# A change to a kernel

A Trainium2 kernel in raw Bass. Each change is traced through the code before it is run; then its result is given, and at the end why.

## The inputs

From the reference program:

~~~python
kernel_name = 'mk_gnn_resnorm_d4_gnn_r8_66ef4c'
~~~

The reference program's inputs, by name, type and shape:

~~~text
x: float32 [6250, 128]
src: int32 [100000]
dst: int32 [100000]
edge_type_32: int32 [100000]
edge_weight: float32 [100000]
L0_gnn_W_lin: float32 [128, 128]
L0_gnn_b_lin: float32 [128]
L0_gnn_W_att: float32 [256, 4]
L0_gnn_b_att: float32 [4]
L1_gnn_W1: float32 [128, 128]
L1_gnn_b1: float32 [128]
L1_gnn_W2: float32 [128, 128]
L1_gnn_b2: float32 [128]
L2_gnn_W_r: float32 [32, 128, 128]
L2_gnn_Wq_w: float32 [128, 128]
L2_gnn_Wq_b: float32 [128]
L2_gnn_Wk_w: float32 [384, 128]
L2_gnn_Wk_b: float32 [128]
L2_gnn_rule_emb: float32 [100, 128]
L2_gnn_bias: float32 [128]
L2_gnn_ln_gamma: float32 [128]
L2_gnn_ln_beta: float32 [128]
L2_gnn_rule_ids: int32 [4]
L3_gnn_W: float32 [128, 128]
L3_gnn_a_src: float32 [128]
L3_gnn_a_dst: float32 [128]
L3_gnn_bias: float32 [128]
~~~

## The kernel

This version passes the check below. Parts that the changes do not touch are left out, as marked.

~~~python
from contextlib import ExitStack
import concourse.bass as bass
from concourse import mybir
P = 128
D = 128
N_NODES = 6250
N_EDGES = 100000
HEADS = 4
TYPES = 32
RULES = 4
NB = 50
NP = P * NB
NREAL = N_NODES // NB
NC = 784
EP = P * NC
# ... lines 16 to 18 left out
KRING = 6
STEPS = NC // (2 * U)
PAD_NODE = NP - 1
WIDE = 1024
# ... lines 23 to 31 left out
ROW0 = D + 3 * HEADS
# ... lines 33 to 37 left out
I32 = mybir.dt.int32
AX = mybir.AxisListType.X
class Space:
    def __init__(self, nc, name):
        self.nc, self.name, self.ctx, self.sems = nc, name, ExitStack(), []
# ... lines 43 to 50 left out
    def sb(self, name, shape, dt=F32):
        return self.ctx.enter_context(self.nc.sbuf_tensor(f"{self.name}_{name}", shape, dt))
    def ps(self, name, shape, dt=F32):
        return self.ctx.enter_context(self.nc.psum_tensor(f"{self.name}_{name}", shape, dt))
    def sem(self, name):
        self.sems.append(self.nc.alloc_semaphore(f"{self.name}_{name}"))
        return self.sems[-1]
    def block(self):
        return self.nc.Block()
# ... lines 60 to 64 left out
    eng.nop(nofuse=True)
class Chain:
    def __init__(self, eng, sem):
        self.eng, self.sem, self.n, self.step, self.per, self.k = eng, sem, 0, None, 0, 0
# ... lines 69 to 74 left out
    def add(self, ins):
        ins.then_inc(self.sem, 1)
        if self.step is None:
            self.n += 1
        else:
            self.k += 1
    def value(self, back=0):
        return self.n - back if self.step is None else self.step * self.per + (self.n + self.k - back)
    def until(self, back=0, alone=False):
# ... lines 84 to 91 left out
def bc_last(ap, n):
    return ap.unsqueeze(2).to_broadcast([ap.shape[0], ap.shape[1], n])
# ... lines 94 to 103 left out
    half = block // 2
# ... lines 105 to 126 left out
    def __init__(self, nc, s, g, keys, pay=None):
        self.nc, self.g, self.keys, self.pay = nc, g, keys, pay
        self.turn = [s.ps(f"turn{q}", [P, 4, P]) for q in range(2)]
# ... lines 130 to 189 left out
        for at, (kind, _, _) in enumerate(self.steps):
# ... lines 191 to 216 left out
        half = WIDE // 2
        for at, (kind, _, _) in enumerate(self.steps):
# ... lines 219 to 238 left out
        self.nc, self.g, self.raw, self.turns = nc, g, raw, turns
        self.hi, self.lo = s.sb(name + "hib", [P, NC], BF16), s.sb(name + "lob", [P, NC], BF16)
# ... lines 241 to 279 left out
def sort_by_source(nc, g, a, wide, keys, rows, sjn, raw, count_src, count_dst, src_s, at_dst):
    W8 = D + 2 * HEADS
    groups = [list(range(b, min(b + 3, NB))) for b in range(0, NB, 3)]
    with Space(nc, "sa") as s:
# ... lines 284 to 286 left out
        tmp = s.sb("tmp", [P, WIDE], I32)
        bits = s.sb("bits", [P, 8], I32)
        back = s.sb("back", [P, NC], I32)
# ... lines 290 to 294 left out
        net = Network(nc, s, g, keys)
        cleared, zeroed, counted = s.sem("cleared"), s.sem("zeroed"), s.sem("counted")
        fkey = s.sb("fkey", [P, NC])
        hi, lo = s.sb("hi", [P, NC]), s.sb("lo", [P, NC])
        tallies = [Tally(nc, s, g, name, raw[:, k], net.turns) for k, name in enumerate(("s", "t"))]
        ready, io, vs, filled = s.sem("ready"), s.sem("io"), s.sem("vs"), s.sem("filled")
        edges, plain, nodes, weights, other, padded = (s.sem(n) for n in ("edges", "plain", "nodes", "weights", "other", "padded"))
        set_up, w_ready, b_ready, scored = s.sem("setup"), s.sem("wready"), s.sem("bready"), s.sem("scored")
        tpd, xt, pmd, taken, compact = (s.sem(n) for n in ("tpd", "xt", "pmd", "taken", "compact"))
# ... lines 304 to 306 left out
        with s.block() as block:
# ... lines 308 to 419 left out
            def _(sp):
# ... lines 421 to 452 left out
                sp.dma_start(by_nodes(g.scores0), sjn).then_inc(sjs, 16)
                sp.dma_start(by_nodes(g.scores_i), rows[:, :, D:D + HEADS]).then_inc(sis, 16)
                sp.wait_ge(net.ranked, net.per * net.stages - net.late)
                sp.dma_start(g.sorted_a.rearrange("(p j) -> p j", j=WIDE), keys[net.result][0:ROWS, :].bitcast(I32)).then_inc(kept, 16)
                sp.wait_ge(kept, 16)
                sp.dma_start(back[:], g.sorted_a.rearrange("(p j) -> p j", j=NC)).then_inc(fetched, 16)
# ... lines 459 to 462 left out
                sp.wait_ge(filled, 16 * sum(-(-NC * n // (U * QROW)) for _, n in zs))
def spread_terms(nc, table, order, rows, k, sent):
# ... lines 465 to 472 stand in the diff
        net = Network(nc, s, g, keys, pay)
        vs, ready, kept, fetched, filled = (s.sem(n) for n in ("vs", "ready", "kept", "fetched", "filled"))
        fkey = s.sb("fkey", [P, NC])
        hi, lo = s.sb("hi", [P, NC]), s.sb("lo", [P, NC])
        off = s.ps("off", [P, 2])
        pos = [Positions(nc, s, g, f"p{k}", counts[k], starts[k], off[:, k:k + 1]) for k in range(2)]
# ... lines 479 to 486 stand in the diff
                nc.gpsimd.iota(nid_i[:], pattern=[[1, NB]], base=EP, channel_multiplier=NB).then_inc(numbered, 1)
                run.first_term(pool)
                fetch_columns(nc, g, at_dst, sj, got, 0)
                pool.wait_ge(placed, 1)
                spread_terms(nc, g.spread_s, orders[0], rows, 0, sent[0])
# ... lines 492 to 497 stand in the diff
                chain = Chain(eng, vs)
# ... lines 499 to 502 left out
                v.memset(g.src[:, NC:], 0.0).then_inc(ready, 1)
# ... lines 504 to 517 left out
                net.on_vector(eng, place)
                eng.wait_ge(fetched, 16 * 2)
                chain(v.tensor_scalar(part, back, (1 << MID) - 1, None, ALU.bitwise_and))
                chain(v.tensor_copy(g.src[:, 0:NC], part))
                chain(v.tensor_scalar(part, back, MID, TYPES - 1, ALU.logical_shift_right, ALU.bitwise_and))
                chain(v.tensor_copy(g.type[:], part))
# ... lines 524 to 542 stand in the diff
                run.on_scalar(act, 0)
# ... lines 544 to 549 stand in the diff
                sp.dma_start(g.prefix[EP:EP + 1, :], g.zero[0:1, 0:D]).then_inc(rowed, 16)
                sp.dma_start(g.prefix[EP + 1:, :].rearrange("(p c) f -> p (c f)", c=STRANDS), g.zero[:, 0:STRANDS * D]).then_inc(rowed, 16)
                sp.dma_start(g.prefix3[EP:EP + 1, :], nothing[:]).then_inc(rowed, 16)
                sp.dma_start(g.prefix3[EP + 1:, :], g.zero[:, 0:W3]).then_inc(rowed, 16)
                sp.dma_start(g.stats[EP:EP + 1, :], g.zero[0:1, 0:8]).then_inc(rowed, 16)
                sp.dma_start(g.stats[EP + 1:, :], g.zero[:, 0:8]).then_inc(rowed, 16)
                flat = g.spread_q[0:EP, :].rearrange("(p j) w -> p (j w)", j=NC)
                for i in range(NC // U):
# ... lines 558 to 563 stand in the diff
                sp.dma_start(g.sorted_w.rearrange("(p j) -> p j", j=WIDE), pay[net.result][0:ROWS, :]).then_inc(kept, 16)
                sp.wait_ge(kept, 16 * 2)
                sp.dma_start(back, g.sorted_d.rearrange("(p j) -> p j", j=NC)).then_inc(fetched, 16)
# ... lines 567 to 569 left out
                sp.wait_ge(fetched, 16 * 2)
                stats = g.stats[0:EP].rearrange("(p j) w -> p j w", j=NC)
# ... lines 572 to 578 stand in the diff
        self.full = s.sb(name + "full", [P, P])
        self.some = s.sb(name + "some", [P, NB])
        self.lead_i = s.sb(name + "leadi", [P, 1], I32)
        if by_strand:
            self.strand_i = s.sb(name + "strandi", [P, STRANDS], I32)
            self.strand_full = s.sb(name + "strandfull", [P, STRANDS * P])
        self.end_i = s.sb(name + "endi", [P, NB], I32)
        self.start_i = s.sb(name + "starti", [P, NB], I32)
WIDTH, RING, ACCS = 16, 6, 2
BATCHES = [(lo, lo + WIDTH) for lo in range(0, NC - WIDTH, WIDTH)] + [(NC - WIDTH, NC - WIDTH // 2), (NC - WIDTH // 2, NC)]
class Aside:
# ... lines 590 to 593 left out
    def on_vector(self, eng, chain, k):
        pass
    def on_scalar(self, act, k):
        pass
    def on_pool(self, pool, k):
        pass
    def on_tensor(self, pe, k):
        pass
def halved(hot):
    return [hot[:, 0:NB // 2], hot[:, NB // 2:NB]]
class Picks:
    def __init__(self, nc, s, g, nodes, hot, columns):
        self.nc, self.g, self.nodes, self.hot, self.columns = nc, g, nodes, hot, columns
# ... lines 607 to 622 left out
        for i, (lo, hi) in enumerate(self.parts):
# ... lines 624 to 642 left out
        for i, (lo, hi) in enumerate(self.parts):
# ... lines 644 to 649 left out
    def on_scalar(self, act, k, slot, weighed):
# ... lines 651 to 653 left out
        if k >= RING:
            act.wait_ge(weighed, k - RING + 1)
        self.nc.scalar.copy(slot, self.found[:]).then_inc(self.placed, 1)
# ... lines 657 to 663 stand in the diff
        aside.psum(s)
        ys, us, es, weighed, summed = s.sem("ys"), s.sem("us"), s.sem("es"), s.sem("weighed"), s.sem("summed")
        indexed = s.sem("indexed")
        got = [s.sem(f"got{r}") for r in range(RING)]
        stored = [s.sem(f"sto{r}") for r in range(ACCS)]
# ... lines 669 to 676 left out
        with s.block() as block:
# ... lines 678 to 706 left out
            def _(pe):
                for k in range(len(BATCHES)):
                    picks.on_tensor(pe, k)
                    aside.on_tensor(pe, k)
# ... lines 711 to 728 left out
            def _(sp):
# ... lines 730 to 733 left out
                for r in range(ACCS):
                    sp.wait_ge(stored[r], 16 * len(range(r, len(BATCHES), ACCS)))
class Online3:
    wide = D + 2
    def __init__(self, sd, ends):
        self.sd, self.ends = sd, ends
    def end(self, last):
        self.v.tensor_copy(self.ends, last[:, D:D + 2])
    def __call__(self, nc, s, us, es, weighed, order, rows, msg, acc):
        self.nc, self.us, self.es, self.acc = nc, us, es, acc
        self.rows, self.msg, self.v, self.order, self.weighed = rows, msg, nc.vector, order, weighed
        self.gap = s.sb("gap", [P, NC])
# ... lines 746 to 762 stand in the diff
        chain(v.tensor_tensor_scan(most, gap, e, self.most[:, lo:lo + 1], ALU.add, ALU.max))
        chain.add(v.tensor_tensor(d[:, 1], e, most, ALU.subtract))
# ... lines 765 to 777 stand in the diff
TURNS = [(lo, lo + ABREAST) for lo in range(0, STRIDE - ABREAST, ABREAST)] + [(STRIDE - ABREAST, STRIDE - ABREAST // 2), (STRIDE - ABREAST // 2, STRIDE)]
def strands(ap, lo, hi):
# ... lines 780 to 784 left out
def sum_strands(nc, name, g, order, table, prefix, width, weigh, aside, spot=None):
    with Space(nc, name) as s:
        rows = s.sb("rows", [P, RING, WIDTH, width])
        msg = s.sb("msg", [P, WIDTH, D])
        acc = s.sb("acc", [P, ACCS, WIDTH, D])
        keep, kept = s.ps("keep", [P, STRIDE, STRANDS]), s.ps("kept", [P, STRANDS, D])
        idx = s.sb("idx", [P, NC], I32)
        aside.psum(s)
        ys, us, es, weighed, summed = s.sem("ys"), s.sem("us"), s.sem("es"), s.sem("weighed"), s.sem("summed")
        indexed = s.sem("indexed")
        got = [s.sem(f"got{r}") for r in range(RING)]
        stored = [s.sem(f"sto{r}") for r in range(ACCS)]
        w = weigh(nc, s, us, es, weighed, rows, msg)
        full = sum(hi - lo == ABREAST for lo, hi in TURNS)
# ... lines 799 to 840 left out
            def _(pe):
                for k in range(len(TURNS)):
                    if picks:
                        picks.on_tensor(pe, k)
                    aside.on_tensor(pe, k)
# ... lines 846 to 878 left out
    def on_scalar(self, act, k, n):
        pass
    def __init__(self, weight):
        self.weight = weight
    def __call__(self, nc, s, us, es, weighed, rows, msg):
        self.rows, self.msg, self.v, self.weighed = rows, msg, nc.vector, weighed
# ... lines 885 to 890 left out
        rows, msg = by_strand(self.rows[:, k % RING, 0:n, 0:D]), by_strand(self.msg[:, 0:n])
        factor, half = self.factors[:, lo:hi].rearrange("p j c -> p c j"), STRANDS // 2
# ... lines 893 to 896 left out
class Attended0(Weighed):
    def __init__(self, sj):
        self.sj = sj
    def __call__(self, nc, s, us, es, weighed, rows, msg):
        self.nc, self.us, self.es = nc, us, es
        self.a = s.sb("a", [P, 2, WIDTH, HEADS])
        self.b = s.sb("b", [P, 2, WIDTH, HEADS])
        self.share = s.ps("share", [P, 2, WIDTH, HEADS])
        self.rows, self.msg, self.v, self.weighed = rows, msg, nc.vector, weighed
        return self
    def weigh(self, eng, chain, k, lo, hi):
        n = STRANDS * (hi - lo)
        v, a, b, rows, half = self.v, self.a[:, k % 2, 0:n], self.b[:, k % 2, 0:n], self.rows[:, k % RING, 0:n], n // 2
        sj = self.sj.rearrange("p w (c j) -> p c j w", c=STRANDS)[:, :, lo:hi]
# ... lines 911 to 913 left out
        eng.wait_ge(self.es, k + 1)
        share = self.share[:, k % 2, 0:n]
# ... lines 916 to 919 left out
        chain.add(weigh(slice(0, half)))
        weigh(slice(half, n)).then_inc(self.weighed, 1)
        chain.until()
        eng.wait_ge(self.weighed, k + 1)
    def on_scalar(self, eng, k, n):
# ... lines 925 to 934 stand in the diff
        v.tensor_reduce(self.full[:], strands(keep, 0, STRIDE), AX, ALU.min).then_inc(self.gone, 1)
        for c in range(STRANDS):
            lo, hi = c * STRIDE, (c + 1) * STRIDE
            chain.add(v.memset(run[:, lo:lo + 1], float(lo)))
            chain.add(v.tensor_tensor_scan(run[:, lo + 1:hi], keep[:, lo + 1:hi], keep[:, lo + 1:hi], 1.0, ALU.mult, ALU.min))
# ... lines 940 to 949 left out
    def on_tensor(self, pe):
        pe.wait_ge(self.gone, 1)
        for c in range(STRANDS):
            mm = self.nc.tensor.matmul(self.ps[:, :, c], self.full[:, c:c + 1].to_broadcast([P, P]), self.g.ident[:], start=True, stop=True)
        mm.then_inc(self.spread, 1)
# ... lines 955 to 959 left out
            def _(sp):
                for dst, src in pairs:
                    sp.dma_start(dst, src).then_inc(ld, 16)
                sp.wait_ge(ld, 16 * len(pairs))
# ... lines 964 to 969 left out
def by_nodes(table):
    return table.rearrange("(p b) w -> p b w", b=NB)
GROUP = 4
GROUPS = [list(range(b, min(b + GROUP, NB))) for b in range(0, NB, GROUP)]
# ... lines 974 to 976 left out
def span(group):
    return slice(group[0], group[-1] + 1)
class Completion:
    def __init__(self, nc, s, g, order, prefix, width, ps):
        self.nc, self.g, self.order, self.prefix = nc, g, order, prefix
        self.ps, self.row, self.shifted = ps, s.sb("leadrow", [P, width]), s.sb("shifted", [P, P])
        self.turned, self.moved, self.back = s.sem("cturned"), s.sem("cmoved"), s.sem("cback")
        self.lead, self.fixed, self.sent, self.cleared = s.sem("clead"), s.sem("cfixed"), s.sem("csent"), s.sem("ccleared")
    def on_pool(self, pool):
        where = self.order.lead_i
        self.nc.gpsimd.indirect_dma_start(out=self.row[:], out_offset=None, in_=self.prefix,
                                          in_offset=bass.IndirectOffsetOnAxis(ap=where[:, 0:1], axis=0)).then_inc(self.lead, 16)
        pool.wait_ge(self.fixed, 1)
        self.nc.gpsimd.indirect_dma_start(out=self.prefix, out_offset=bass.IndirectOffsetOnAxis(ap=where[:, 0:1], axis=0),
                                          in_=self.row[:], in_offset=None).then_inc(self.sent, 16)
        pool.wait_ge(self.sent, 16)
    def on_tensor(self, pe):
        self.nc.tensor.transpose(self.ps[:, 0], self.g.tail[:, 0], self.g.ident[:]).then_inc(self.turned, 1)
        pe.wait_ge(self.moved, 1)
        self.nc.tensor.transpose(self.ps[:, 1], self.shifted[:], self.g.ident[:]).then_inc(self.back, 1)
# ... lines 997 to 1006 left out
    def __init__(self, nc, s, g, order, prefix, ps, back):
        self.nc, self.g, self.order, self.prefix = nc, g, order, prefix
        self.ps, self.back, self.row, self.shifted = ps, back, s.sb("leadrow", [P, STRANDS, D]), s.sb("shifted", [P, P, STRANDS])
        self.turned, self.moved, self.returned = s.sem("cturned"), s.sem("cmoved"), s.sem("cback")
        self.lead, self.fixed, self.sent, self.cleared = s.sem("clead"), s.sem("cfixed"), s.sem("csent"), s.sem("ccleared")
# ... lines 1012 to 1023 left out
        ps = self.ps.rearrange("p u q -> p (u q)").rearrange("p (q c) -> p q c", c=STRANDS)
# ... lines 1025 to 1033 left out
        shifted, ps = self.shifted[:].rearrange("p q c -> p (q c)"), self.ps.rearrange("p u q -> p (u q)")
# ... lines 1035 to 1044 left out
    def __init__(self, nc, s, g, name):
        self.nc, self.g = nc, g
        self.m, self.r = s.sb(name + "m", [P, NB]), s.sb(name + "r", [P, NB])
        self.sq = s.sb(name + "sq", [P, GROUP, D])
        self.asked, self.squared, self.rooted = s.sem(name + "asked"), s.sem(name + "squared"), s.sem(name + "rooted")
# ... lines 1050 to 1064 left out
    def on_scalar(self, act, k, y):
        self.square(act, k, y)
        self.root(act, k, k)
    def apply(self, eng, chain, k, out, y, done, root=None):
# ... lines 1069 to 1074 left out
    for k, group in enumerate(GROUPS):
# ... lines 1076 to 1079 left out
    def __init__(self, nc, s, g, rows, some):
        self.nc, self.g, self.xl, self.some = nc, g, rows[:, :, 0:D], some
        self.none, self.part = s.sb("none", [P, NB]), s.sb("xlpart", [P, GROUP, D])
# ... lines 1083 to 1096 left out
        vs, normed, stored = s.sem("vs"), s.sem("normed"), s.sem("stored")
        got = [s.sem(f"got{k}") for k in range(len(GROUPS))]
        with s.block() as block:
            @block.gpsimd
            def _(pool):
                done.on_pool(pool)
                fetch_groups(nc, g.prefix, O.dst, agg, got)
            @block.tensor
            def _(pe):
                done.on_tensor(pe)
# ... lines 1107 to 1121 left out
            def _(act):
                for k, group in enumerate(GROUPS):
                    norm.on_scalar(act, k, agg[:, span(group)])
            @block.sync
            def _(sp):
                for group in GROUPS:
                    sp.wait_ge(normed, group[-1] + 1)
                    sp.dma_start(by_nodes(g.table1)[:, span(group)], g.x[:, span(group)]).then_inc(stored, 16)
                sp.wait_ge(stored, 16 * len(GROUPS))
# ... lines 1131 to 1136 left out
        self.ids, self.rows = s.sb("ids", [RULES, 1], I32), s.sb("rows", [RULES, D])
# ... lines 1138 to 1140 left out
        self.ld, self.got, self.avg, self.m1, self.a1, self.m2, self.a2, self.m3 = (
            s.sem(n) for n in ("ld", "tgot", "avg", "m1", "a1", "m2", "a2", "m3"))
    def psum(self, s):
        bank, n = s.ps("p", [P, 2 * P + 3 * (TYPES + RULES)]), TYPES + RULES
# ... lines 1145 to 1157 left out
        for dst, src in loads:
            act.dma_start(dst, src).then_inc(self.ld, 16)
    def on_pool(self, pool, k):
        if k == 20:
            pool.wait_ge(self.ld, self.loads)
            self.nc.gpsimd.indirect_dma_start(out=self.rows[:], out_offset=None, in_=self.a["L2_gnn_rule_emb"],
                                              in_offset=bass.IndirectOffsetOnAxis(ap=self.ids[:, 0:1], axis=0)).then_inc(self.got, 16)
# ... lines 1165 to 1204 left out
        ph, py = s.ps("ph", [P, GROUP, P]), s.ps("py", [P, GROUP, P])
# ... lines 1206 to 1209 left out
        vs, added, turned, took, hidden, rectified = (s.sem(m) for m in ("vs", "added", "turned", "took", "hidden", "rectified"))
        out, read, normed, turned2, took2, scored = (s.sem(m) for m in ("out", "read", "normed", "turned2", "took2", "scored"))
        q_ready, k_ready, stored, sent = s.sem("qready"), s.sem("kready"), s.sem("stored"), s.sem("sent")
        got = [s.sem(f"got{k}") for k in range(n)]
# ... lines 1214 to 1274 left out
                def add(i):
                    b = span(GROUPS[i])
                    eng.wait_ge(got[i], 16 * len(GROUPS[i]))
                    v.tensor_tensor(agg[:, b], agg[:, b], g.x[:, b], ALU.add).then_inc(added, 1)
# ... lines 1279 to 1347 left out
    def __init__(self, nc, s, g, a):
        self.nc, self.g, self.a = nc, g, a
        self.w, self.wT, self.att = s.sb("w", [P, W3]), s.sb("wT", [P, D]), s.sb("att", [P, 2])
        self.bias2, self.gamma, self.beta, self.bias3 = (s.sb(n, [P, D]) for n in ("bias2", "gamma", "beta", "bias3"))
        self.ld, self.m1, self.a1, self.m2 = (s.sem(n) for n in ("ld", "m1", "a1", "m2"))
        self.loads = 16 * 7
# ... lines 1354 to 1362 left out
        for dst, src in loads:
# ... lines 1364 to 1385 left out
        wide, init, first = s.sb("wide", [P, NC, 2]), s.sb("init", [P, W3]), s.sb("first", [P, 1], I32)
# ... lines 1387 to 1390 left out
        vs, scaled, normed, turned, took, scored, ready = (s.sem(m) for m in ("vs", "scaled", "normed", "turned", "took", "scored", "ready"))
# ... lines 1392 to 1482 left out
    def __init__(self, nc, s, g, order, prefix, ends, ps, rows_ps):
        super().__init__(nc, s, g, order, prefix, W3, ps)
        self.ends, self.rows_ps = ends, rows_ps
        self.pre, self.carry = s.sb("pre", [P, 6, P]), s.sb("carry", [P, 4, P])
        self.top, self.f = s.sb("ctop", [P, 4]), s.sb("cf", [P, 4])
        self.asked, self.made, self.asked2, self.made2, self.vs = (s.sem(n) for n in ("casked", "cmade", "casked2", "cmade2", "cvs"))
# ... lines 1489 to 1497 left out
    def on_scalar(self, act):
        act.wait_ge(self.asked, 1)
        self.nc.scalar.activation(self.pre[:, 4:6], self.pre[:, 2:4], ACT.Exp).then_inc(self.made, 1)
        act.wait_ge(self.asked2, 1)
        self.nc.scalar.activation(self.f[:, 0:2], self.top[:, 2:4], ACT.Exp).then_inc(self.made2, 1)
# ... lines 1503 to 1539 left out
    def __init__(self, nc, s, hn):
        self.nc, self.hn, self.own = nc, hn, s.sb("own", [P, NB])
    def on_vector(self, eng, chain, k):
        if k == 20:
            v, own = self.nc.vector, self.own[:]
            chain(v.tensor_tensor(own, self.hn[:, :, D], self.hn[:, :, D + 1], ALU.add))
            chain(v.scalar_tensor_tensor(own, own, 0.2, own, ALU.mult, ALU.max))
# ... lines 1547 to 1557 left out
            def _(pool):
                done.on_pool(pool)
                fetch_groups(nc, g.prefix3, O.dst, agg, got)
            @block.tensor
            def _(pe):
                done.on_tensor(pe)
# ... lines 1564 to 1624 left out
class Positions:
    def __init__(self, nc, s, g, name, count, start, off):
        self.nc, self.g, self.count, self.start, self.off = nc, g, count, start, off
        self.upto = s.sb(name + "upto", [P, NB])
        self.tot, self.offd = s.sem(name + "tot"), s.sem(name + "offd")
    def on_vector(self, eng, chain):
# ... lines 1631 to 1635 left out
        chain(v.tensor_scalar(self.start, self.upto[:], self.off, None, ALU.add))
    def on_tensor(self, pe):
# ... lines 1638 to 1647 stand in the diff
        v.tensor_copy(self.edge[:, 0:1], key[:, NC - 1:NC]).then_inc(self.a1, 1)
        chain(v.memset(self.row[:], -1.0))
        chain.add(v.tensor_tensor(keep[:, 1:NC], key[:, 1:NC], key[:, 0:NC - 1], ALU.is_equal))
# ... lines 1651 to 1654 left out
        v.tensor_reduce(self.edge[:, 1:2], keep[:], AX, ALU.min).then_inc(self.a3, 1)
        eng.wait_ge(self.m3, 1)
        chain(v.tensor_copy(self.order.full[:], self.ps[:, 1]))
    def on_tensor(self, pe):
# ... lines 1659 to 1683 left out
def row_leads(nc, s, name, g, o, run):
    v = nc.vector
    lead = s.sb(name + "lead", [P, 2])
# ... lines 1687 to 1696 left out
FETCHED = [0, 264, 528, NC]
CHUNKS = list(zip(FETCHED, FETCHED[1:]))
LOOKED = NC - FETCHED[2]
QUAD, PAIR, MASKS = 4, 2, 8
def fetch_columns(nc, g, at_dst, sj, got, c):
    for j in range(FETCHED[c], FETCHED[c + 1]):
# ... lines 1703 to 1715 stand in the diff
        v.tensor_copy(self.first[:], self.src_s[:, 0:1]).then_inc(self.named, 1)
    def first_term(self, pool):
        pool.wait_ge(self.named, 1)
        self.nc.gpsimd.indirect_dma_start(out=self.init[:], out_offset=None, in_=self.g.scores_i,
                                          in_offset=bass.IndirectOffsetOnAxis(ap=self.first[:, 0:1], axis=0)).then_inc(self.started, 16)
    def prepare(self, chain):
        v, both = self.nc.vector, self.both
# ... lines 1723 to 1725 left out
    def terms(self, eng, chain):
        eng.wait_ge(self.loaded, 16)
# ... lines 1728 to 1750 left out
    def on_scalar(self, act, c):
        lo, hi = CHUNKS[c]
        act.wait_ge(self.asked, c + 1)
        x = self.x[:, :, 0:hi - lo].rearrange("p t j w -> p t (j w)")
        self.nc.scalar.activation(x, x, ACT.Exp).then_inc(self.made, 1)
class LookUp:
# ... lines 1757 to 1809 left out
    def on_vector(self, eng):
        v = self.nc.vector
        eng.wait_ge(self.dug, 2)
        for m in range(self.pairs + 1):
            r, at = m * PAIR // MASKS, m * PAIR % MASKS
            if m < self.pairs:
                if at == 0:
                    if r >= 2:
                        eng.wait_ge(self.picked, (r - 1) * MASKS // PAIR)
                    v.tensor_tensor(self.mask[:, r % 2], bc_mid(self.g.iota[:, 0:NB], MASKS),
                                    bc_last(self.lo[:, r * MASKS:(r + 1) * MASKS], NB), ALU.is_equal).then_inc(self.masked, 1)
# ... lines 1821 to 1827 left out
            if m:
                eng.wait_ge(self.picked, m)
                j = FETCHED[2] + PAIR * (m - 1)
# ... lines 1831 to 1842 stand in the diff
    def on_pool(self, pool):
        where = self.order.lead_i
        self.nc.gpsimd.indirect_dma_start(out=self.row[:], out_offset=None, in_=self.g.stats,
                                          in_offset=bass.IndirectOffsetOnAxis(ap=where[:, 0:1], axis=0)).then_inc(self.lead, 16)
        pool.wait_ge(self.fixed, 1)
        self.nc.gpsimd.indirect_dma_start(out=self.g.stats, out_offset=bass.IndirectOffsetOnAxis(ap=where[:, 0:1], axis=0),
                                          in_=self.row[:], in_offset=None).then_inc(self.sent, 16)
        pool.wait_ge(self.sent, 16)
    def on_tensor(self, pe):
# ... lines 1852 to 1859 left out
    def on_scalar(self, act):
        act.wait_ge(self.asked, 1)
        self.nc.scalar.activation(self.pre[:, 4:6], self.pre[:, 2:4], ACT.Exp).then_inc(self.made, 1)
        act.wait_ge(self.asked2, 1)
        self.nc.scalar.activation(self.f[:], self.f[:], ACT.Exp).then_inc(self.made2, 1)
    def before(self, chain):
        v, pre, carry = self.nc.vector, self.pre, self.carry
        v.memset(carry[:, 0], 0.0)
        v.memset(carry[:, 1], -BIG)
        v.tensor_scalar(self.b4[:], self.order.keep[:, 0:1].to_broadcast([P, HEADS]), BIG, -BIG, ALU.mult, ALU.add)
        chain(v.tensor_scalar(pre[:, 0], self.order.full[0:HEADS, :], BIG, -BIG, ALU.mult, ALU.add))
    def on_vector(self, eng, chain):
# ... lines 1872 to 1882 left out
        v.tensor_tensor_scan(carry[:, 0, 1:P], pre[:, 5, 0:P - 1], run[:, 0:P - 1], 0.0, ALU.mult, ALU.add).then_inc(self.moved, 1)
        eng.wait_ge(self.returned, 1)
        eng.wait_ge(self.lead, 16)
# ... lines 1886 to 1889 left out
        eng.wait_ge(self.made2, 1)
        chain(v.tensor_tensor(top[:, 0], self.back[:, 0], f[:, HEADS:8], ALU.mult))
# ... lines 1892 to 1959 stand in the diff
def layer0(nc, g, O, rows, sj_d, spare):
# ... lines 1961 to 1967 stand in the diff
        self.one, self.two = one, two
    def psum(self, s):
# ... lines 1970 to 1973 left out
    def on_vector(self, eng, chain, k):
        self.one.on_vector(eng, chain, k)
        self.two.on_vector(eng, chain, k)
    def on_scalar(self, act, k):
        self.one.on_scalar(act, k)
        self.two.on_scalar(act, k)
    def on_pool(self, pool, k):
        self.one.on_pool(pool, k)
        self.two.on_pool(pool, k)
    def on_tensor(self, pe, k):
        self.one.on_tensor(pe, k)
        self.two.on_tensor(pe, k)
# ... lines 1986 to 2076 left out
    def on_scalar(self, act, k):
        if k:
            return
        for r in range(RULES):
            act.wait_ge(self.asked, r + 1)
            self.nc.scalar.activation(self.ex[:, r], self.ex[:, r], ACT.Exp).then_inc(self.made, 1)
# ... lines 2083 to 2243 left out
def kernel_body(nc, a, out, layers=4):
    with Space(nc, "g") as s:
# ... lines 2246 to 2260 left out
        g.src, g.dst = s.sb("src", [P, NC + 16]), s.sb("dst", [P, NC + 16])
        g.type, g.weight = s.sb("type", [P, NC]), s.sb("weight", [P, NC])
        O.dst = Order(s, "do", True)
        with Space(nc, "first") as f:
            rows, sjn, sj = f.sb("rows", [P, NB, ROW0]), f.sb("sjn", [P, NB, HEADS]), f.sb("sj", [P, NC, HEADS])
# ... lines 2266 to 2272 stand in the diff
                g.zero, g.steps = q.sb("zero", [P, U * QROW]), q.sb("steps", [P, P, TALLY], BF16)
                wide = q.sb("wide", [P, 4, WIDE], I32)
                keys = [q.sb(f"key{h}", [P, WIDE]) for h in range(2)]
                pay = [wide[:, 3, :].bitcast(F32), q.sb("pay1", [P, WIDE])]
# ... lines 2277 to 2287 stand in the diff
        'L2_gnn_Wk_b', 'L2_gnn_rule_emb', 'L2_gnn_bias', 'L2_gnn_ln_gamma', 'L2_gnn_ln_beta', 'L2_gnn_rule_ids',
        'L3_gnn_W', 'L3_gnn_a_src', 'L3_gnn_a_dst', 'L3_gnn_bias']
# ... lines 2290 to 2305 left out
~~~

## The check

Each version is built for the chip and then run in the instruction-level simulator with its race detector on. The run must end, and the outputs must be finite and agree with the reference within bounds. A version can fail by a data race, a semaphore race, a deadlock, NaN or inf, wrong values, a read of memory that it has not written, or a refusal by the build. The simulator fills memory that was never written with NaN and refuses most reads of bytes that still belong to an earlier tile.

## Change 1, to the kernel above

~~~diff
--- before.py
+++ after.py
@@ -465,8 +465,10 @@
     for b in range(NB):
         nc.gpsimd.indirect_dma_start(out=table, out_offset=bass.IndirectOffsetOnAxis(ap=order.start_i[:, b:b + 1], axis=0),
                                      in_=rows[:, b, D + k * HEADS:D + (k + 1) * HEADS], in_offset=None).then_inc(sent, 16)
-def sort_by_target(nc, g, a, wide, keys, pay, counts, starts, at_dst, sjn, sj, got, rows, orders, sent, raw, src_s, ends):
+def sort_by_target(nc, g, a, wide, keys, pay, counts, starts, at_dst, sjn, sj, got, rows, orders, sent, raw, src_s, sj_d):
+    n = len(GROUPS)
     with Space(nc, "sd") as s:
+        ends = s.sb("ends", [P, 8])
         tmp = s.sb("tmp", [P, WIDE], I32)
         back, part = raw[:, 0], raw[:, 1]
         nothing, rowed = s.sb("nothing", [1, W3]), s.sem("rowed")
@@ -479,8 +481,16 @@
         nid_i, nid = s.sb("nidi", [P, NB], I32), s.sb("nid", [P, NB])
         look = LookUp(nc, s, g, net, at_dst, sjn, sj, fkey[:], hi[:], lo[:], tmp[:].bitcast(F32))
         numbered, placed = s.sem("numbered"), s.sem("placed")
-        run = Running(nc, s, g, orders[0], sj, got, src_s, ends, wide[:, 0:3].rearrange("p k j -> p (k j)").bitcast(F32), keys[0][:, 0:NC])
-        leads = row_leads(nc, s, "e0", g, orders[0], keys[1][:, 0:NC - 1])
+        run = Running(nc, s, g, orders[0], sj, got, src_s, wide[:, 0:3].rearrange("p k j -> p (k j)").bitcast(F32), keys[0][:, 0:NC])
+        leads = [row_leads(nc, s, f"e{k}", g, orders[k], keys[1][:, 0:NC - 1]) for k in range(2)]
+        bank = [net.turn[h][:].rearrange("p u q -> p (u q)") for h in range(2)]
+        carry = CarryStats(nc, s, g, orders[0], ends, bank[0], pay[1][:])
+        marks = Marks(nc, s, g, "md", g.dst, orders[1], run.marks.ps, run.marks.nbr)
+        strand_ends = StrandEnds(nc, s, g, orders[1], keys[0][:, 0:NC], bank[1])
+        nodes = tmp[:, 0:NB * 8].bitcast(F32).rearrange("p (b w) -> p b w", w=8)
+        first, init = s.sb("firstd", [P, 1], I32), s.sb("initd", [P, HEADS])
+        named, started, loaded, rated, tabled, half = (s.sem("n" + m) for m in ("named", "started", "loaded", "rated", "tabled", "half"))
+        taken = [s.sem(f"taken{k}") for k in range(n)]
         with s.block() as block:
             @block.gpsimd
             def _(pool):
@@ -492,6 +502,15 @@
                 fetch_columns(nc, g, at_dst, sj, got, 1)
                 pool.wait_ge(placed, 2)
                 spread_terms(nc, g.spread_0, orders[1], rows, 1, sent[1])
+                pool.wait_ge(run.stored, 16 * len(CHUNKS))
+                carry.on_pool(pool)
+                for k, group in enumerate(GROUPS):
+                    for b in group:
+                        nc.gpsimd.indirect_dma_start(out=nodes[:, b, :], out_offset=None, in_=g.stats,
+                                                     in_offset=bass.IndirectOffsetOnAxis(ap=orders[0].end_i[:, b:b + 1], axis=0)).then_inc(taken[k], 16)
+                pool.wait_ge(named, 1)
+                nc.gpsimd.indirect_dma_start(out=init[:], out_offset=None, in_=g.scores0,
+                                             in_offset=bass.IndirectOffsetOnAxis(ap=first[:, 0:1], axis=0)).then_inc(started, 16)
             @block.vector
             def _(eng):
                 v = nc.vector
@@ -524,19 +543,39 @@
                 chain(v.tensor_scalar(part, back, HIGH, None, ALU.logical_shift_right))
                 v.tensor_scalar(g.dst[:, 0:NC], part, -float(KEY0), None, ALU.add)
                 run.marks.on_vector(eng, chain)
-                leads(chain)
+                leads[0](chain)
                 run.prepare(chain)
+                carry.before(chain)
                 run.terms(eng, chain)
                 run.chunk(eng, chain, 0)
                 look.on_vector(eng)
                 run.chunk(eng, chain, 1)
                 run.chunk(eng, chain, 2)
-                v.tensor_copy(ends, run.both[:, NC]).then_inc(run.ended, 1)
+                v.tensor_copy(ends[:], run.both[:, NC]).then_inc(run.ended, 1)
+                v.tensor_copy(first[:], g.dst[:, 0:1]).then_inc(named, 1)
+                carry.on_vector(eng, chain)
+                marks.on_vector(eng, chain)
+                leads[1](chain)
+                strand_ends.on_vector(eng, chain)
+                for k, group in enumerate(GROUPS):
+                    b = span(group)
+                    eng.wait_ge(taken[k], 16 * len(group))
+                    chain.add(v.tensor_copy(rows[:, b, D + HEADS:D + 2 * HEADS], nodes[:, b, HEADS:8]))
+                    chain(v.tensor_scalar(nodes[:, b, 0:HEADS], nodes[:, b, 0:HEADS], 1e-16, None, ALU.add))
+                    v.reciprocal(rows[:, b, D + 2 * HEADS:ROW0], nodes[:, b, 0:HEADS]).then_inc(rated, 1)
+                eng.wait_ge(loaded, 16)
+                eng.wait_ge(started, 16)
+                for w in range(HEADS):
+                    chain.add(v.tensor_tensor_scan(sj_d[:, w, :], orders[1].keep[:], run.si[:, :, w], init[:, w:w + 1], ALU.mult, ALU.add))
             @block.tensor
             def _(pe):
                 net.on_tensor(pe, lambda t: pos[t].on_tensor(pe) if t < 2 else None)
                 run.marks.on_tensor(pe)
                 look.on_tensor(pe)
+                pe.wait_ge(run.ended, 1)
+                carry.on_tensor(pe)
+                marks.on_tensor(pe)
+                strand_ends.on_tensor(pe)
             @block.scalar
             def _(act):
                 net.on_scalar(act)
@@ -544,6 +583,7 @@
                 look.on_scalar(act)
                 run.on_scalar(act, 1)
                 run.on_scalar(act, 2)
+                carry.on_scalar(act)
             @block.sync
             def _(sp):
                 sp.wait_ge(ready, 1)
@@ -558,6 +598,7 @@
                     sp.dma_start(flat[:, i * U * QROW:(i + 1) * U * QROW], g.zero[:]).then_inc(filled, 16)
                 sp.wait_ge(sent[0], 16 * NB)
                 sp.dma_start(run.si[:], g.spread_s[0:EP, :].rearrange("(p j) w -> p j w", j=NC)).then_inc(run.loaded, 16)
+                sp.dma_start(by_nodes(g.table0)[:, :, 0:D + HEADS], rows[:, :, 0:D + HEADS]).then_inc(half, 16)
                 sp.wait_ge(net.ranked, net.per * net.stages - net.late)
                 sp.dma_start(g.sorted_d.rearrange("(p j) -> p j", j=WIDE), keys[net.result][0:ROWS, :].bitcast(I32)).then_inc(kept, 16)
                 sp.wait_ge(net.ranked, net.per * net.stages)
@@ -572,7 +613,14 @@
                 for c, (lo, hi) in enumerate(CHUNKS):
                     sp.wait_ge(run.scanned, HEADS * (c + 1))
                     sp.dma_start(stats[:, lo:hi], run.both[:, 1 + lo:1 + hi]).then_inc(run.stored, 16)
-                sp.wait_ge(run.stored, 16 * len(CHUNKS))
+                sp.wait_ge(sent[1], 16 * NB)
+                sp.dma_start(run.si[:], g.spread_0[0:EP, :].rearrange("(p j) w -> p j w", j=NC)).then_inc(loaded, 16)
+                for k, group in enumerate(GROUPS):
+                    b = span(group)
+                    sp.wait_ge(rated, k + 1)
+                    sp.dma_start(by_nodes(g.table0)[:, b, D + HEADS:ROW0], rows[:, b, D + HEADS:ROW0]).then_inc(tabled, 16)
+                sp.wait_ge(half, 16)
+                sp.wait_ge(tabled, 16 * n)
 class Order:
     def __init__(self, s, name, by_strand=False):
         self.keep = s.sb(name + "keep", [P, NC])
@@ -657,7 +705,7 @@
 def sum_messages(nc, name, g, order, table, prefix, width, weigh, aside, spot):
     with Space(nc, name) as s:
         rows = s.sb("rows", [P, RING, WIDTH, width])
-        msg = s.sb("msg", [P, WIDTH, D])
+        msg = s.ps("msg", [P, WIDTH, D])
         wide = weigh.wide
         acc = s.sb("acc", [P, ACCS, WIDTH, wide])
         idx = s.sb("idx", [P, NC], I32)
@@ -746,17 +794,17 @@
         self.most = s.sb("most", [P, NC + 1])
         self.e, self.old = s.sb("e", [P, WIDTH]), s.sb("old", [P, WIDTH])
         self.d = s.sb("d", [P, 2, 2, WIDTH])
-        self.x = s.sb("xx", [P, 2, 2, WIDTH])
+        self.x, self.share = s.sb("xx", [P, 2, WIDTH]), s.ps("share", [P, 2, WIDTH])
         return self
     def start(self, chain):
         v = self.v
         chain.add(v.memset(self.most[:, 0:1], -BIG))
         chain(v.tensor_scalar(self.gap[:], self.order.keep[:], BIG, -BIG, ALU.mult, ALU.add))
     def factor(self, k, lo, u):
-        return self.x[:, k % 2, 0, u:u + 1]
+        return self.x[:, k % 2, u:u + 1]
     def weigh(self, eng, chain, k, lo, hi, before):
         n, h = hi - lo, k % 2
-        v, e, old, d, x = self.v, self.e[:, 0:n], self.old[:, 0:n], self.d[:, h, :, 0:n], self.x[:, h, :, 0:n]
+        v, e, old, d, x, share = self.v, self.e[:, 0:n], self.old[:, 0:n], self.d[:, h, :, 0:n], self.x[:, h, 0:n], self.share[:, h, 0:n]
         rows, out, gap, most = self.rows[:, k % RING, 0:n], self.acc[:, k % ACCS, 0:n], self.gap[:, lo:hi], self.most[:, 1 + lo:1 + hi]
         chain(v.tensor_tensor(e, rows[:, :, D], self.sd[:, lo:hi], ALU.add))
         chain(v.scalar_tensor_tensor(e, e, 0.2, e, ALU.mult, ALU.max))
@@ -765,13 +813,14 @@
         chain(v.tensor_tensor(old, gap, self.most[:, lo:hi], ALU.add))
         v.tensor_tensor(d[:, 0], old, most, ALU.subtract).then_inc(self.us, 1)
         chain.add(v.tensor_copy(out[:, :, D], most))
-        eng.wait_ge(self.es, k + 1)
-        v.tensor_tensor(self.msg[:, 0:n], rows[:, :, 0:D], bc_last(x[:, 1], D), ALU.mult).then_inc(self.weighed, 1)
-        chain.add(v.tensor_tensor_scan(out[:, :, D + 1], x[:, 0], x[:, 1], before[:, D + 1:D + 2], ALU.mult, ALU.add))
+        eng.wait_ge(self.es, 2 * (k + 1))
+        v.tensor_tensor(self.msg[:, 0:n], rows[:, :, 0:D], bc_last(share, D), ALU.mult).then_inc(self.weighed, 1)
+        chain.add(v.tensor_tensor_scan(out[:, :, D + 1], x, share, before[:, D + 1:D + 2], ALU.mult, ALU.add))
         eng.wait_ge(self.weighed, k + 1)
     def on_scalar(self, eng, k, n):
         eng.wait_ge(self.us, k + 1)
-        self.nc.scalar.activation(self.x[:, k % 2, :, 0:n], self.d[:, k % 2, :, 0:n], ACT.Exp).then_inc(self.es, 1)
+        self.nc.scalar.activation(self.share[:, k % 2, 0:n], self.d[:, k % 2, 1, 0:n], ACT.Exp).then_inc(self.es, 1)
+        self.nc.scalar.activation(self.x[:, k % 2, 0:n], self.d[:, k % 2, 0, 0:n], ACT.Exp).then_inc(self.es, 1)
 STRANDS = 4
 STRIDE = NC // STRANDS
 ABREAST = WIDTH // STRANDS
@@ -925,10 +974,10 @@
         eng.wait_ge(self.us, k + 1)
         self.nc.scalar.activation(self.b[:, k % 2, 0:n], self.a[:, k % 2, 0:n], ACT.Exp).then_inc(self.es, 1)
 class StrandEnds:
-    def __init__(self, nc, s, g, order):
+    def __init__(self, nc, s, g, order, run, bank):
         self.nc, self.g, self.order = nc, g, order
-        self.run, self.lead, self.own = s.sb("srun", [P, NC]), s.sb("slead", [P, STRANDS]), s.sb("sown", [P, STRANDS])
-        self.full, self.ps = s.sb("sfull", [P, STRANDS]), s.ps("sps", [P, P, STRANDS])
+        self.run, self.lead, self.own = run, s.sb("slead", [P, STRANDS]), s.sb("sown", [P, STRANDS])
+        self.full, self.ps = s.sb("sfull", [P, STRANDS]), bank.rearrange("p (q c) -> p q c", c=STRANDS)
         self.gone, self.spread = s.sem("sgone"), s.sem("sspread")
     def on_vector(self, eng, chain):
         v, g, keep, run, lead, own = self.nc.vector, self.g, self.order.keep[:], self.run, self.lead, self.own
@@ -1638,10 +1687,10 @@
         pe.wait_ge(self.tot, 1)
         self.nc.tensor.matmul(self.off, self.g.after[:], self.upto[:, NB - 1:NB], start=True, stop=True).then_inc(self.offd, 1)
 class Marks:
-    def __init__(self, nc, s, g, name, key, order):
+    def __init__(self, nc, s, g, name, key, order, ps, nbr):
         self.nc, self.g, self.key, self.order = nc, g, key, order
         self.edge, self.row = s.sb(name + "edge", [P, 2]), s.sb(name + "row", [1, P])
-        self.ps, self.nbr = s.ps(name + "ps", [P, 2, P]), s.ps(name + "nbr", [P, 1])
+        self.ps, self.nbr = ps, nbr
         self.a1, self.a2, self.a3, self.m1, self.m2, self.m3 = (s.sem(name + n) for n in ("a1", "a2", "a3", "m1", "m2", "m3"))
     def on_vector(self, eng, chain):
         v, key, keep = self.nc.vector, self.key, self.order.keep
@@ -1703,13 +1752,13 @@
         nc.gpsimd.indirect_dma_start(out=sj[:, j, :], out_offset=None, in_=g.scores0,
                                      in_offset=bass.IndirectOffsetOnAxis(ap=at_dst[:, j:j + 1], axis=0)).then_inc(got[c], 16)
 class Running:
-    def __init__(self, nc, s, g, so, sj, got, src_s, ends, spare, gap):
-        self.nc, self.g, self.so, self.sj, self.got, self.src_s, self.ends = nc, g, so, sj, got, src_s, ends
+    def __init__(self, nc, s, g, so, sj, got, src_s, spare, gap):
+        self.nc, self.g, self.so, self.sj, self.got, self.src_s = nc, g, so, sj, got, src_s
         self.si, self.both, self.gap = s.sb("si", [P, NC, HEADS]), s.sb("both", [P, NC + 1, 8]), gap
         most = max(hi - lo for lo, hi in CHUNKS)
         self.x = spare[:, 0:2 * most * HEADS].rearrange("p (t j w) -> p t j w", t=2, w=HEADS)
         self.first, self.init = s.sb("first", [P, 1], I32), s.sb("init", [P, HEADS])
-        self.marks = Marks(nc, s, g, "ms", src_s, so)
+        self.marks = Marks(nc, s, g, "ms", src_s, so, s.ps("msps", [P, 2, P]), s.ps("msnbr", [P, 1]))
         self.named, self.started, self.loaded, self.asked, self.made, self.scanned, self.stored, self.ended = (
             s.sem("r" + n) for n in ("named", "started", "loaded", "asked", "made", "scanned", "stored", "ended"))
     def name(self, v):
@@ -1831,12 +1880,11 @@
                 v.tensor_reduce(self.sj[:, j:j + PAIR, :], self.prod[:, (m - 1) % 2].rearrange("p c l h -> p c h l"), AX, ALU.add).then_inc(self.kept, 1)
         eng.wait_ge(self.kept, self.pairs)
 class CarryStats:
-    def __init__(self, nc, s, g, order, ends):
+    def __init__(self, nc, s, g, order, ends, bank, spare):
         self.nc, self.g, self.order, self.ends = nc, g, order, ends
-        bank = s.ps("cbank", [P, 2 * (P + HEADS)])
         self.ps = bank[0:HEADS, 0:2 * P].rearrange("p (t q) -> p t q", t=2)
-        self.back = bank[:, 2 * P:].rearrange("p (t w) -> p t w", t=2)
-        self.pre, self.carry = s.sb("cpre", [HEADS, 6, P]), s.sb("ccarry", [HEADS, 2, P])
+        self.back = bank[:, 2 * P:2 * (P + HEADS)].rearrange("p (t w) -> p t w", t=2)
+        self.pre, self.carry = (spare[0:HEADS, lo * P:hi * P].rearrange("p (k q) -> p k q", q=P) for lo, hi in ((0, 6), (6, 8)))
         self.row, self.b4, self.top, self.f = s.sb("crow", [P, 8]), s.sb("cb4", [P, HEADS]), s.sb("ctop", [P, 2, HEADS]), s.sb("cf", [P, 8])
         self.turned, self.asked, self.made, self.moved, self.returned = (s.sem("c" + n) for n in ("turned", "asked", "made", "moved", "returned"))
         self.asked2, self.made2, self.lead, self.fixed, self.sent = (s.sem("c" + n) for n in ("asked2", "made2", "lead", "fixed", "sent"))
@@ -1892,68 +1940,6 @@
         chain(v.tensor_tensor(row[:, 0:HEADS], row[:, 0:HEADS], f[:, 0:HEADS], ALU.mult))
         chain(v.tensor_tensor(row[:, 0:HEADS], row[:, 0:HEADS], top[:, 0], ALU.add))
         v.tensor_copy(row[:, HEADS:8], top[:, 1]).then_inc(self.fixed, 1)
-def source_softmax(nc, g, O, rows, so, sent, sj_d, ends):
-    n = len(GROUPS)
-    with Space(nc, "st") as s:
-        wide0, run = s.sb("wide0", [P, NC, HEADS]), s.sb("run", [P, NC - 1])
-        first, init = s.sb("first", [P, 1], I32), s.sb("init", [P, HEADS])
-        nodes = s.sb("nodes", [P, NB, 8])
-        marks = Marks(nc, s, g, "md", g.dst, O.dst)
-        carry = CarryStats(nc, s, g, so, ends)
-        strand_ends = StrandEnds(nc, s, g, O.dst)
-        leads = row_leads(nc, s, "e1", g, O.dst, run[:])
-        vs, named, loaded, started, ready, tabled, half = (s.sem(m) for m in ("vs", "named", "loaded", "started", "ready", "tabled", "half"))
-        taken = [s.sem(f"taken{k}") for k in range(n)]
-        with s.block() as block:
-            @block.gpsimd
-            def _(pool):
-                carry.on_pool(pool)
-                for k, group in enumerate(GROUPS):
-                    for b in group:
-                        nc.gpsimd.indirect_dma_start(out=nodes[:, b, :], out_offset=None, in_=g.stats,
-                                                     in_offset=bass.IndirectOffsetOnAxis(ap=so.end_i[:, b:b + 1], axis=0)).then_inc(taken[k], 16)
-                pool.wait_ge(named, 1)
-                nc.gpsimd.indirect_dma_start(out=init[:], out_offset=None, in_=g.scores0,
-                                             in_offset=bass.IndirectOffsetOnAxis(ap=first[:, 0:1], axis=0)).then_inc(started, 16)
-            @block.tensor
-            def _(pe):
-                carry.on_tensor(pe)
-                marks.on_tensor(pe)
-                strand_ends.on_tensor(pe)
-            @block.vector
-            def _(eng):
-                v = nc.vector
-                chain = Chain(eng, vs)
-                v.tensor_copy(first[:], g.dst[:, 0:1]).then_inc(named, 1)
-                carry.before(chain)
-                carry.on_vector(eng, chain)
-                marks.on_vector(eng, chain)
-                leads(chain)
-                strand_ends.on_vector(eng, chain)
-                for k, group in enumerate(GROUPS):
-                    b = span(group)
-                    eng.wait_ge(taken[k], 16 * len(group))
-                    chain.add(v.tensor_copy(rows[:, b, D + HEADS:D + 2 * HEADS], nodes[:, b, HEADS:8]))
-                    chain(v.tensor_scalar(nodes[:, b, 0:HEADS], nodes[:, b, 0:HEADS], 1e-16, None, ALU.add))
-                    v.reciprocal(rows[:, b, D + 2 * HEADS:ROW0], nodes[:, b, 0:HEADS]).then_inc(ready, 1)
-                eng.wait_ge(loaded, 16)
-                eng.wait_ge(started, 16)
-                for w in range(HEADS):
-                    chain.add(v.tensor_tensor_scan(sj_d[:, w, :], O.dst.keep[:], wide0[:, :, w], init[:, w:w + 1], ALU.mult, ALU.add))
-            @block.scalar
-            def _(act):
-                carry.on_scalar(act)
-            @block.sync
-            def _(sp):
-                sp.dma_start(by_nodes(g.table0)[:, :, 0:D + HEADS], rows[:, :, 0:D + HEADS]).then_inc(half, 16)
-                sp.wait_ge(sent[1], 16 * NB)
-                sp.dma_start(wide0[:], g.spread_0[0:EP, :].rearrange("(p j) w -> p j w", j=NC)).then_inc(loaded, 16)
-                for k, group in enumerate(GROUPS):
-                    b = span(group)
-                    sp.wait_ge(ready, k + 1)
-                    sp.dma_start(by_nodes(g.table0)[:, b, D + HEADS:ROW0], rows[:, b, D + HEADS:ROW0]).then_inc(tabled, 16)
-                sp.wait_ge(half, 16)
-                sp.wait_ge(tabled, 16 * n)
 def blocks(ap):
     n = ap.shape[1] // P
     return ap[:, 0:n * P].rearrange("p (b q) -> p b q", q=P)
@@ -1961,7 +1947,7 @@
     with Space(nc, "l0r") as q:
         hot = [blocks(ap) for ap in spare]
         hot.append(q.sb("hot", [P, NB - sum(h.shape[1] for h in hot), P])[:])
-        sum_strands(nc, "l0z", g, O.dst, g.table0, g.prefix, ROW0, Attended0(sj_d[:]), Residual0(nc, q, g, rows, O.dst.some[:]), (rows, hot))
+        sum_strands(nc, "l0z", g, O.dst, g.table0, g.prefix, ROW0, Attended0(sj_d), Residual0(nc, q, g, rows, O.dst.some[:]), (rows, hot))
     tail0(nc, g, O)
 class Beside(Aside):
     def __init__(self, one, two):
@@ -2266,7 +2252,8 @@
             src_s, count_src, start_src = f.sb("srcs", [P, NC]), f.sb("csrc", [P, NB]), f.sb("ssrc", [P, NB])
             at_dst = f.sb("atdst", [P, NC], I32)
             count_dst, start_dst = f.sb("cdst", [P, NB]), f.sb("sdst", [P, NB])
-            got, ends = [f.sem(f"got{c}") for c in range(2)], f.sb("ends", [P, 8])
+            got = [f.sem(f"got{c}") for c in range(2)]
+            sj_d = sj[:].rearrange("p j w -> p (j w)").rearrange("p (w j) -> p w j", w=HEADS)
             sent = [f.sem(f"sent{k}") for k in range(2)]
             orders = (Order(f, "so"), O.dst)
             with Space(nc, "prep") as q:
@@ -2277,11 +2264,8 @@
                 raw = q.sb("raw", [P, 2, NC], I32)
                 sort_by_source(nc, g, a, wide, keys, rows, sjn[:], raw, count_src[:], count_dst[:], src_s[:], at_dst[:])
                 sort_by_target(nc, g, a, wide, keys, pay, (count_src[:], count_dst[:]), (start_src[:], start_dst[:]),
-                               at_dst, sjn[:], sj, got, rows, orders, sent, raw, src_s, ends[:])
-            with Space(nc, "mid") as q:
-                sj_d = q.sb("sjd", [P, HEADS, NC])
-                source_softmax(nc, g, O, rows, orders[0], sent, sj_d, ends[:])
-                layer0(nc, g, O, rows, sj_d, (sj[:].rearrange("p j w -> p (j w)"), src_s[:]))
+                               at_dst, sjn[:], sj, got, rows, orders, sent, raw, src_s, sj_d)
+            layer0(nc, g, O, rows, sj_d, (src_s[:], at_dst[:].bitcast(F32)))
         layers1_to_3(nc, g, O, a, out)
 _INS = ['x', 'src', 'dst', 'edge_type_32', 'edge_weight', 'L0_gnn_W_lin', 'L0_gnn_b_lin', 'L0_gnn_W_att', 'L0_gnn_b_att',
         'L1_gnn_W1', 'L1_gnn_b1', 'L1_gnn_W2', 'L1_gnn_b2', 'L2_gnn_W_r', 'L2_gnn_Wq_w', 'L2_gnn_Wq_b', 'L2_gnn_Wk_w',
~~~

### Trace

1. Hunks in order.
   - `sort_by_target`: gets `sj_d`, a local `ends`, two `row_leads`, `CarryStats` on `net.turn[0]` and `pay[1]`, a second `Marks` on the first one's PSUM, `StrandEnds` on `keys[0]` and `net.turn[1]`, `nodes` inside `tmp`, and `firstd`, `initd` and new semaphores.
   - Pool, Vector, PE, ScalarE and SP streams: the former `source_softmax` work is appended; `wide0` becomes `run.si`.
   - `sum_messages`: `msg` moves to PSUM.
   - `Online3`: `x` is split into SBUF `x` and PSUM `share`, with two `es` increments per batch.
   - `StrandEnds`, `Marks`, `CarryStats`: storage is passed in; `Running` no longer gets `ends` and hands `Marks` its PSUM.
   - `source_softmax` is removed. `sj_d` aliases `sj`. The spare areas for `hot` become `src_s` and `at_dst`.

2. Shapes. `net.turn[h]` is [P,4,128] fp32, 2048 B, one bank, flattened to 512 columns. `CarryStats` takes 2*(128+4) = 264 columns; `StrandEnds` takes 128*4 = 512, exactly the bank. `pay[1]` has 1024 columns: 6*128 for `pre`, 2*128 for `carry`, the whole row. `nodes` needs 50*8 = 400 of 1024. `sj_d` needs 4*784 = 3136, equal to `sj`. All fit.

3. Is `pay[1]` free when `carry.before(chain)` writes it? SP reads `pay[net.result]` with increment on `kept`, waits `kept` 32, and only then issues the `back` load on `fetched`. Vector has `eng.wait_ge(fetched, 16 * 2)` before `carry.before`. That read has landed. `LookUp` receives `net`, whose hidden lines could touch the payload; its printed lines use `self.mask`, `self.prod`, `self.lo`, and nothing printed touches `pay`.

4. `before` has moved ahead of `run.terms`. It reads `orders[0].keep` and `orders[0].full`; the latter is written by `chain(v.tensor_copy(self.order.full[:], self.ps[:, 1]))` in `run.marks.on_vector`, already called. `pre[:, 0]` and `carry` then stay untouched until `carry.on_vector`, because `run.x` is in `wide[:, 0:3]` and `run.gap` in `keys[0]`.

5. Does PE read `ends` or overwrite a bank too soon? The block boundary that ordered this is gone. `pe.wait_ge(run.ended, 1)` stands in its place, and `v.tensor_copy(ends[:], run.both[:, NC]).then_inc(run.ended, 1)` follows the look-up and all three chunks. `look.on_vector` ends on `eng.wait_ge(self.kept, self.pairs)`, so the evacuations that feed its results precede it. Bank 0 is then PE's.

6. The second `Marks` writes the first's `ps` and `nbr`. Vector's last read of `ps[:, 1]` is chained. The new PE sequence sits after `run.ended` and is driven by the second object's own `a1`..`a3`, incremented after `carry.on_vector`. `strand_ends.on_tensor` waits `gone`, incremented later still. Its four matmuls each start afresh on disjoint columns and accumulate nothing, so the bank-wide flag clearing the Trainium skill describes for PSUM costs nothing.

7. Pool. `pool.wait_ge(run.stored, 16 * len(CHUNKS))` is 48, reached by three stores behind `scanned` 4, 8, 12. It orders the `stats` gather after the stores and, through Vector, after `leads[0]` wrote `lead_i`. `carry.on_pool` waits `fixed`, writes, waits `sent`, then the node gathers start. Their destination is `tmp`; look-up use of it ended before chunk 2. Were the pad rows of `stats` landed? The `rowed` wait is not in the printed lines; 567 to 569 are hidden, so this is not settled by guessing.

8. Can Pool and SP block each other? SP stores the chunks before it waits `sent[1]`; Pool issues `spread_terms(... sent[1])` before waiting `stored`, behind `placed` 2 from the sort. Vector chunk 2 needs nothing issued after that wait. Then `lead`, `fixed`, `taken[0..12]`, `rated` 1..13 advance in turn; the last group has 2 blocks, 32 against `16 * len(group)` = 32. `named` is incremented before `carry.on_vector`. No cycle.

9. `run.si` is overwritten by the `spread_0` load after SP has seen `scanned` 12 and `sent[1]` 800. The terms from `si` feed those scans. Vector reads it after `loaded` 16, and `init` after `started` 16. Both waits stand before the four scans.

10. `sj_d` overwrites `sj`. Pool's fetches into `sj` are awaited through `got`, the look-up columns by `kept`, and the chunks' reads precede the last scans through the chain. The former `spare` included `sj`; the new one holds `src_s` and `at_dst`, so live `sj_d` is not clobbered in layer 0. The blocks are 6 + 6 + 38 = 50, so `hot` grows 9216 B while the 12544 B `sjd` disappears.

11. `rows[:, b, D + HEADS:D + 2 * HEADS]` is rewritten by Vector while spread 1 read those columns. Does `taken` order it? Queue order alone is no proof, but by the DMA page all 16 engines post a SWDGE increment, and a later descriptor's completion means the earlier ones on that engine's queue have finished reading, so a full `taken` count covers the spreads' reads. Pool's gathers wait for `lead`, `fixed` and a full carry write after the spreads; no printed line makes Vector wait `sent[1]`. In the removed block `sent[1]` was awaited only by its SP, but a block boundary stood between the spreads and the rewrite. That boundary is gone, with the stream order between these DMAs unchanged, so the order rests on Vector's waits for `lead` and `taken`; it remains a residual risk. The early `half` DMA reads columns 0:132, disjoint from the writes at 132:140.

12. `Online3`, k = 0: Vector increments `us` to 1; ScalarE writes `share` (es 1) and `x` (es 2); Vector waits `2 * (k + 1)` = 2. At k = 1 the wait is 4. At k = 49, the last batch, it is 100. Can ScalarE write the other half of the `share` bank while Vector still reads? The scan is added by `chain.add`, and the first `chain(...)` of the next `weigh` waits past it before `us` rises. Between `us` and the `es` wait, Vector's printed instruction is the copy of `most`, in SBUF. No bank conflict.

13. Operands: `msg` product has one PSUM input (`share`) and an fp32 PSUM output; the scan has `x` in SBUF and `share` in PSUM. Each instruction has a single PSUM tensor input, which the Trainium skill's PSUM page requires. Exponents keep their pairing: `share` from `d[..,1]`, `x` from `d[..,0]`. `msg` is 16*128*4 = 8192 B, four banks, plus one for `share`; the picks' share of the other three is hidden, as are the readers of `msg`.

14. Added SBUF in the sort space is about 0.7 KiB (the `mdrow` row is 512 B); the total cannot be formed. New semaphore names carry an `n`, `c`, `md` or `s` prefix and do not repeat a printed one.

15. Weighing: no printed line yields a certain fault. The riskiest new access is the reuse of the `net.turn` banks by PE, closed by `pe.wait_ge(run.ended, 1)`. Remaining risk is the PSUM count in `sum_messages`, the hidden look-up scratch and the `rows` rewrite. The forecast is a pass.

Verdict before the run: it passes the check (chance of passing: 77 in 100).

### Result

The version passed the check. It also gave the right result on a Trainium2 chip.

## Why change 1 passed

A near version read memory that it had not written, or went out of bounds:

~~~text
RuntimeError: Attempt to read data for sbuf tensor first_rows (id: 28) accessed memory that's partially uninitialized
~~~

From that version to this one:

~~~diff
--- before.py
+++ after.py
@@ -490,5 +490,5 @@
         nodes = tmp[:, 0:NB * 8].bitcast(F32).rearrange("p (b w) -> p b w", w=8)
         first, init = s.sb("firstd", [P, 1], I32), s.sb("initd", [P, HEADS])
-        named, started, loaded, ready, tabled, half = (s.sem("n" + m) for m in ("named", "started", "loaded", "ready", "tabled", "half"))
+        named, started, loaded, rated, tabled, half = (s.sem("n" + m) for m in ("named", "started", "loaded", "rated", "tabled", "half"))
         taken = [s.sem(f"taken{k}") for k in range(n)]
         with s.block() as block:
@@ -563,5 +563,5 @@
                     chain.add(v.tensor_copy(rows[:, b, D + HEADS:D + 2 * HEADS], nodes[:, b, HEADS:8]))
                     chain(v.tensor_scalar(nodes[:, b, 0:HEADS], nodes[:, b, 0:HEADS], 1e-16, None, ALU.add))
-                    v.reciprocal(rows[:, b, D + 2 * HEADS:ROW0], nodes[:, b, 0:HEADS]).then_inc(ready, 1)
+                    v.reciprocal(rows[:, b, D + 2 * HEADS:ROW0], nodes[:, b, 0:HEADS]).then_inc(rated, 1)
                 eng.wait_ge(loaded, 16)
                 eng.wait_ge(started, 16)
@@ -618,5 +618,5 @@
                 for k, group in enumerate(GROUPS):
                     b = span(group)
-                    sp.wait_ge(ready, k + 1)
+                    sp.wait_ge(rated, k + 1)
                     sp.dma_start(by_nodes(g.table0)[:, b, D + HEADS:ROW0], rows[:, b, D + HEADS:ROW0]).then_inc(tabled, 16)
                 sp.wait_ge(half, 16)
~~~

The weak point is a Python name. `sort_by_target` already binds `ready` in `vs, ready, kept, fetched, filled`. That handle is incremented by `v.memset(g.src[:, NC:], 0.0).then_inc(ready, 1)` and awaited by SP's opening `sp.wait_ge(ready, 1)`.

The near version unpacked its new semaphore into `ready` before the block was traced. The memset, the reciprocals and both SP waits therefore shared one semaphore. After the early increment, `sp.wait_ge(ready, k + 1)` at k = 0 is already met. SP can then issue the `table0` store of `rows[:, b, D + HEADS:ROW0]` before the first `v.reciprocal` fills columns 136 to 139. Columns 132 to 135 already held the terms that `spread_terms` sends with k = 1, which fits the message "first_rows ... partially uninitialized". The message names the tensor, not the instruction, so this store is the likely reader. The three differing places change only this name.

In the passing version `rated` is a fresh name whose only printed increment is the reciprocal's. `sp.wait_ge(rated, k + 1)` then requires k + 1 finished groups, 13 at the end.

The rule comes from the code: a wait counts every increment on the bound handle, and a rebound name changes that handle for all later uses.

The trace in hindsight. Step 8 decides only part of it: it has `rated` advance 1..13, but does not ask whether another instruction increments the same handle. Step 15 names the `net.turn` banks as the riskiest access and does not ask about a reused name.

Step 14 is false: "New semaphore names carry an `n`, `c`, `md` or `s` prefix". The thirteen from `s.sem(f"taken{k}")`, `taken0` to `taken12`, carry none of these. It checked allocation names, while the near fault lay in the Python binding.

Steps 3, 7 and 13 left points open on left-out lines: look-up scratch, pad rows, and PSUM space with the readers of `msg`. The build settles the space. The simulator and chip runs showed no fault from the others or from step 11's `rows` rewrite.

To carry over. When a block is merged into a function that already has semaphores, compare each newly unpacked Python name with those bound earlier, and count every increment on the handle each wait uses, starting with its first wait.
